# Rework of the last ten graphs: PSUM bank assignment and the tail instruction order on all compute engines

A Trainium2 kernel in raw Bass, reviewed for correctness before it was run.

## The reference

~~~python
import numpy as np
import jax
import jax.numpy as jnp
def _softmax(x, axis=-1):
    return jax.nn.softmax(x, axis=axis)
def _gelu(x):
    return jax.nn.gelu(x, approximate=True)
def _silu(x):
    return jax.nn.silu(x)
def _sigmoid(x):
    return jax.nn.sigmoid(x)
def _layernorm(x, axis=-1, eps=1e-05):
    m = jnp.mean(x, axis=axis, keepdims=True)
    v = jnp.var(x, axis=axis, keepdims=True)
    return (x - m) / jnp.sqrt(v + eps)
def _scatter_add(tgt, idx, src, axis=0):
    return tgt.at[idx].add(src)
def _segment_sum(src, seg, n):
    return jax.ops.segment_sum(src, seg, n)
kernel_name = 'mk_adj_resnorm_d1_adj_r2_a13a8f'
def setup_inputs(seed: int=0):
    np.random.seed(seed)
    _w = jnp.asarray
    def _rec_inputs():
        import jax
        import jax.numpy as jnp
        _gk = jax.random.key(seed)
        x = -0.0001538 + 1 * jax.random.normal(jax.random.fold_in(_gk, 1), (128, 128, 384), jnp.float32)
        _a = jax.random.bernoulli(jax.random.fold_in(_gk, 2), 0.0625, (128, 128, 128))
        _a = jnp.logical_or(_a, jnp.swapaxes(_a, -1, -2))
        _a = jnp.logical_or(_a, jnp.eye(128, dtype=bool))
        _af = _a.astype(jnp.float32)
        _af = _af * jax.random.uniform(jax.random.fold_in(_gk, 3), (128, 128, 128), jnp.float32, 0.05, 4.42607)
        adj = _af
        return (x, adj)
    x, adj = _rec_inputs()
    def _L0_gnn_setup():
        import jax, jax.numpy as jnp
        import numpy as np
        NUM_HEADS = 12
        HIDDEN = 384
        HEAD = HIDDEN // NUM_HEADS
        SCALE = HIDDEN ** (-0.5)
        key = jax.random.key(seed)
        ks = jax.random.split(key, 8)
        B, N = (16, 256)
        std = HIDDEN ** (-0.5)
        return {'x': jax.random.normal(ks[0], (B, N, HIDDEN), dtype=jnp.float32), 'encoding_bias': jax.random.normal(ks[1], (B, N, N), dtype=jnp.float32), 'Wq': jax.random.normal(ks[2], (HIDDEN, HIDDEN), dtype=jnp.float32) * std, 'Wk': jax.random.normal(ks[3], (HIDDEN, HIDDEN), dtype=jnp.float32) * std, 'Wv': jax.random.normal(ks[4], (HIDDEN, HIDDEN), dtype=jnp.float32) * std, 'bv': jax.random.normal(ks[5], (HIDDEN,), dtype=jnp.float32) * 0.01, 'Wo': jax.random.normal(ks[6], (HIDDEN, HIDDEN), dtype=jnp.float32) * std, 'bo': jax.random.normal(ks[7], (HIDDEN,), dtype=jnp.float32) * 0.01}
    _L0_gnn_all = _L0_gnn_setup()
    _L0_gnn_in = {k: v for k, v in _L0_gnn_all.items() if k in ('Wq', 'Wk', 'Wv', 'bv', 'Wo', 'bo')}
    del _L0_gnn_all
    return {'x': x, 'adj': adj, 'L0_gnn_Wq': _L0_gnn_in['Wq'], 'L0_gnn_Wk': _L0_gnn_in['Wk'], 'L0_gnn_Wv': _L0_gnn_in['Wv'], 'L0_gnn_bv': _L0_gnn_in['bv'], 'L0_gnn_Wo': _L0_gnn_in['Wo'], 'L0_gnn_bo': _L0_gnn_in['bo']}
def reference(x, adj, L0_gnn_Wq, L0_gnn_Wk, L0_gnn_Wv, L0_gnn_bv, L0_gnn_Wo, L0_gnn_bo):
    import jax
    import jax.numpy as jnp
    def _L0_gnn_ref(x, encoding_bias, Wq, Wk, Wv, bv, Wo, bo):
        import jax, jax.numpy as jnp
        import numpy as np
        NUM_HEADS = 12
        HIDDEN = 384
        HEAD = HIDDEN // NUM_HEADS
        SCALE = HIDDEN ** (-0.5)
        B, N, _ = x.shape
        q = (x @ Wq.T).reshape(B, N, NUM_HEADS, HEAD)
        k = (x @ Wk.T).reshape(B, N, NUM_HEADS, HEAD)
        v = (x @ Wv.T + bv).reshape(B, N, NUM_HEADS, HEAD)
        a = jnp.einsum('bnhd,bmhd->bhnm', q, k) * SCALE + encoding_bias[:, None, :, :]
        pad_mask = jnp.all(a == 0, axis=-1)
        a = jnp.where(pad_mask[..., None], -jnp.inf, a)
        a = jax.nn.softmax(a, axis=-1)
        a = jnp.nan_to_num(a)
        o = jnp.einsum('bhnm,bmhd->bnhd', a, v).reshape(B, N, HIDDEN)
        return o @ Wo.T + bo
    x = _layernorm(x + _L0_gnn_ref(x, adj, L0_gnn_Wq, L0_gnn_Wk, L0_gnn_Wv, L0_gnn_bv, L0_gnn_Wo, L0_gnn_bo), axis=-1)
    return x
_drawn_inputs = setup_inputs
def setup_inputs(seed=0):
    import zlib
    import numpy as np
    out = dict(_drawn_inputs(seed))
    spreads = {}
    factors = {'L0_gnn_bv': 5.273, 'L0_gnn_bo': 5.82}
    for name, (base, spread) in spreads.items():
        noise = np.random.default_rng([zlib.crc32(name.encode()), seed]).standard_normal(out[name].shape)
        drawn = base * np.exp(spread * noise) if base else spread * noise
        out[name] = jnp.asarray(drawn.astype(out[name].dtype))
    for name, factor in factors.items():
        out[name] = (out[name] * factor).astype(out[name].dtype)
    return out
~~~

## The kernel before

This version passed the check below.

~~~python
import concourse.bass as bass
from concourse import mybir
from contextlib import ExitStack
BATCH, N, HIDDEN, HEADS = 128, 128, 384, 12
HEAD = HIDDEN // HEADS
P = 128
CHUNKS = HIDDEN // P
ROWS = P // HEAD
QUAD = 4
QUADS = BATCH // QUAD
TOK = QUAD * N
QK = 2 * CHUNKS
HALF = HEADS // 2
SCALE = float(HIDDEN) ** -0.5
EPS = 1e-5
WARM_UP = 30
BIG = 3.0e38
LN_STEPS = 3
TAIL_BANK = (1, 0, 0, 1)
W_PARTS = ([(slice(k * P, (k + 1) * P), SCALE) for k in range(CHUNKS)] +
           [(slice(i * HIDDEN, (i + 1) * HIDDEN), 1.0) for i in range(1, 4)])
MASK_STEPS = 6
PAIR = 2 * N
PAIR_QUADS = (QUADS - 1,)
LAST = QUADS - 1
TAIL = BATCH - 10
def pair_blocks(n):
    return 2 * (n % CHUNKS), 2 * (n % CHUNKS) + 1
def pair_tokens(n):
    return slice(PAIR * (n // CHUNKS), PAIR * (n // CHUNKS + 1))
def home(t):
    return 0 if t <= TAIL else TAIL_BANK[t % QUAD]
def in_spare(t):
    return t <= TAIL and t % 2 == 0
def attention_kernel(nc, x, xT, adj, wq_t, wk_t, wv_t, wo_t, bv, bo, out):
    f32 = mybir.dt.float32
    f32r = mybir.dt.float32r
    ACT = mybir.ActivationFunctionType
    ALU = mybir.AluOpType
    AX = mybir.AxisListType
    ctx = ExitStack()
    with ctx:
        def sb(name, shape, dt=f32):
            return ctx.enter_context(nc.sbuf_tensor(name, shape, dt))
        def bank(name):
            return ctx.enter_context(nc.psum_tensor(name, [P, 512], f32))
        def sem(name):
            return ctx.enter_context(nc.semaphore(name))
        x_sb = [sb(f"x_sb{p}", [P, QUAD, HIDDEN]) for p in range(2)]
        adj_sb = [sb(f"adj_sb{p}", [P, QUAD, N]) for p in range(2)]
        xT_raw = sb("xT_raw", [P, CHUNKS, TOK])
        xT_hi = [sb(f"xT_hi{p}", [P, CHUNKS, TOK], f32r) for p in range(2)]
        xT_lo = [sb(f"xT_lo{p}", [P, CHUNKS, TOK], f32r) for p in range(2)]
        qkT = [sb(f"qkT{p}", [P, QK, TOK]) for p in range(2)]
        v_sb = [sb(f"v_sb{p}", [P, QUAD, HIDDEN]) for p in range(2)]
        neg_a = [sb(f"neg_a{p}", [P, HEADS, N]) for p in range(2)]
        neg_max = [sb(f"neg_max{p}", [P, HEADS]) for p in range(2)]
        row_sum = [sb(f"row_sum{p}", [P, HEADS]) for p in range(2)]
        probs = [sb(f"probs{p}", [P, HEADS, N]) for p in range(2)]
        fold = sb("fold", [P, HEADS, N // 2])
        neg_sum = sb("neg_sum", [P, HEADS])
        live = sb("live", [P, HEADS])
        inv_sum = sb("inv_sum", [P, HEADS])
        row_scale = sb("row_scale", [P, HEADS])
        pT = [sb(f"pT{p}", [P, HEADS, N]) for p in range(2)]
        oT_hi = sb("oT_hi", [P, CHUNKS, N], f32r)
        oT_lo = sb("oT_lo", [P, CHUNKS, N], f32r)
        y_sb = sb("y_sb", [P, HIDDEN])
        stats = sb("stats", [P, 6])
        mean_var = sb("mean_var", [P, 2])
        var_eps = sb("var_eps", [P, 1])
        minus_half = sb("minus_half", [P, 1])
        inv_std = sb("inv_std", [P, 1])
        out_sb = sb("out_sb", [P, QUAD, HIDDEN])
        w_raw = sb("w_raw", [P, CHUNKS, 4 * HIDDEN])
        w_hi = sb("w_hi", [P, CHUNKS, 4 * HIDDEN], f32r)
        w_lo = sb("w_lo", [P, CHUNKS, 4 * HIDDEN], f32r)
        bv_sb = sb("bv_sb", [P, HIDDEN])
        bo_sb = sb("bo_sb", [P, HIDDEN])
        ident = sb("ident", [P, P])
        score_bank = ctx.enter_context(nc.psum_tensor("score_bank", [P, ROWS, 512], f32))
        spare = score_bank[:, 0:CHUNKS, HIDDEN:512]
        pT_bank = [bank(f"pT_bank{i}") for i in range(2)]
        turn_bank = [bank(f"turn_bank{i}") for i in range(2)]
        w_loaded = [sem(f"w_loaded_{name}") for name in "qkvo"]
        b_loaded = sem("b_loaded")
        xT_loaded = sem("xT_loaded")
        x_loaded = [sem(f"x_loaded{p}") for p in range(2)]
        adj_loaded = [sem(f"adj_loaded{p}") for p in range(2)]
        out_stored = [sem(f"out_stored{b}") for b in range(QUAD)]
        ident_steps = sem("ident_steps")
        w_hi_done = sem("w_hi_done")
        w_lo_done = sem("w_lo_done")
        xT_hi_done = sem("xT_hi_done")
        xT_lo_done = sem("xT_lo_done")
        qk_psum = sem("qk_psum")
        qk_done = sem("qk_done")
        v_psum = sem("v_psum")
        v_done = sem("v_done")
        scores_psum = sem("scores_psum")
        neg_a_done = sem("neg_a_done")
        exp_done = sem("exp_done")
        fold_done = sem("fold_done")
        mask_steps = sem("mask_steps")
        scale_done = sem("scale_done")
        probs_done = sem("probs_done")
        pT_psum = sem("pT_psum")
        pT_done = sem("pT_done")
        oT_psum = sem("oT_psum")
        oT_hi_done = sem("oT_hi_done")
        oT_lo_done = sem("oT_lo_done")
        y_psum = sem("y_psum")
        y_read = sem("y_read")
        ln_steps = sem("ln_steps")
        inv_std_done = sem("inv_std_done")
        out_done = sem("out_done")
        xb_done = sem("xb_done")
        block = ctx.enter_context(nc.Block())
        @block.sync
        def _(sp):
            for b in range(QUAD):
                sp.sem_inc(out_stored[b], 16)
            def load_x(q):
                sp.dma_start(x_sb[q % 2][:, :, :], x[bass.ds(QUAD * q, QUAD), :, :]
                             .rearrange("b n f -> n b f")).then_inc(x_loaded[q % 2], 16)
            def load_adj(q):
                sp.dma_start(adj_sb[q % 2][:, :, :], adj[bass.ds(QUAD * q, QUAD), :, :]
                             .rearrange("b n m -> n b m")).then_inc(adj_loaded[q % 2], 16)
            def load_xT(q):
                sp.dma_start(xT_raw[:, :, :], xT[bass.ds(q, 1), :, :, :]
                             .rearrange("q p c t -> p (q c) t")).then_inc(xT_loaded, 16)
            load_xT(0)
            for i, w in enumerate((wq_t, wk_t, wv_t, wo_t)):
                sp.dma_start(w_raw[:, :, i * HIDDEN:(i + 1) * HIDDEN],
                             w.rearrange("(c p) o -> p c o", p=P)).then_inc(w_loaded[i], 16)
            for vec, tile in ((bv, bv_sb), (bo, bo_sb)):
                sp.dma_start(tile[:, :], vec.rearrange("(a f) -> a f", a=1).broadcast_to([P, HIDDEN]))\
                  .then_inc(b_loaded, 16)
            load_adj(0)
            load_adj(1)
            sp.wait_ge(xT_lo_done, CHUNKS)
            load_xT(1)
            load_x(0)
            load_x(1)
            sp.wait_ge(xT_lo_done, 2 * CHUNKS)
            load_xT(2)
            for q in range(QUADS):
                for b in range(QUAD):
                    if b == 2 and q + 3 < QUADS:
                        sp.wait_ge(xT_lo_done, CHUNKS * (q + 3))
                        load_xT(q + 3)
                    sp.wait_ge(out_done, QUAD * q + b + 1)
                    sp.dma_start(out[bass.ds(QUAD * q + b, 1), :, :].rearrange("b n f -> n (b f)"),
                                 out_sb[:, b, :]).then_inc(out_stored[b], 16)
                    if b == 1 and q + 2 < QUADS:
                        sp.wait_ge(neg_a_done, 16 * q + 16)
                        load_adj(q + 2)
                if q + 2 < QUADS:
                    load_x(q + 2)
            for b in range(QUAD):
                sp.wait_ge(out_stored[b], 16 * (QUADS + 1))
        @block.tensor
        def _(pe):
            def split_product(dst, stat_hi, stat_lo, mov_hi, mov_lo):
                for c in range(CHUNKS):
                    nc.tensor.matmul(dst, stat_hi(c), mov_hi(c), start=(c == 0), stop=False)
                    nc.tensor.matmul(dst, stat_hi(c), mov_lo(c), start=False, stop=False)
                    last = nc.tensor.matmul(dst, stat_lo(c), mov_hi(c), start=False, stop=(c == CHUNKS - 1))
                return last
            def project_qk(q, n, turn):
                p = q % 2
                if q not in PAIR_QUADS:
                    split_product(turn_bank[turn][:, :],
                                  lambda c: w_hi[:, c, n * P:(n + 1) * P], lambda c: w_lo[:, c, n * P:(n + 1) * P],
                                  lambda c: xT_hi[p][:, c, :], lambda c: xT_lo[p][:, c, :]).then_inc(qk_psum, 1)
                    return
                tok = pair_tokens(n)
                for i, k in enumerate(pair_blocks(n)):
                    last = split_product(turn_bank[turn][:, i * PAIR:(i + 1) * PAIR],
                                         lambda c: w_hi[:, c, k * P:(k + 1) * P],
                                         lambda c: w_lo[:, c, k * P:(k + 1) * P],
                                         lambda c: xT_hi[p][:, c, tok], lambda c: xT_lo[p][:, c, tok])
                last.then_inc(qk_psum, 1)
            def project_v(t, turn):
                p, tok = (t // QUAD) % 2, slice((t % QUAD) * N, (t % QUAD + 1) * N)
                split_product(turn_bank[turn][:, 0:HIDDEN],
                              lambda c: xT_hi[p][:, c, tok], lambda c: xT_lo[p][:, c, tok],
                              lambda c: w_hi[:, c, 2 * HIDDEN:3 * HIDDEN],
                              lambda c: w_lo[:, c, 2 * HIDDEN:3 * HIDDEN]).then_inc(v_psum, 1)
            def scores(t):
                p, tok = (t // QUAD) % 2, slice((t % QUAD) * N, (t % QUAD + 1) * N)
                if t > 0:
                    pe.wait_ge(neg_a_done, 4 * t)
                for c in range(CHUNKS):
                    for r in range(ROWS):
                        row = slice(HEAD * r, HEAD * (r + 1))
                        last = nc.tensor.matmul(score_bank[:, r, c * N:(c + 1) * N], qkT[p][row, c, tok],
                                                qkT[p][row, CHUNKS + c, tok], start=True, stop=True)
                        if c == CHUNKS - 1:
                            last.then_inc(scores_psum, 1)
            def transpose_probs(t, pair):
                pe.wait_ge(probs_done, 2 * t + pair + 1)
                for r in range(2):
                    trio = 2 * pair + r
                    if pair == 1:
                        pe.wait_ge(pT_done, 4 * t + r + 1)
                    for c in range(CHUNKS):
                        last = nc.tensor.transpose(pT_bank[r][:, c * N:(c + 1) * N],
                                                   probs[t % 2][:, 3 * trio + c, :], ident[:, :])
                    last.then_inc(pT_psum, 1)
            def attend(t):
                p, b = (t // QUAD) % 2, t % QUAD
                pe.wait_ge(v_done, t + 1)
                pe.wait_ge(pT_done, 4 * t + 4)
                if in_spare(t):
                    pe.wait_ge(neg_a_done, 4 * (t + 2))
                for c in range(CHUNKS):
                    for r in range(ROWS):
                        h, part = ROWS * c + r, slice(HEAD * r, HEAD * (r + 1))
                        if in_spare(t):
                            dst = score_bank[part, c, HIDDEN:512]
                        else:
                            dst = turn_bank[home(t)][part, c * N:(c + 1) * N]
                        last = nc.tensor.matmul(dst, v_sb[p][:, b, HEAD * h:HEAD * (h + 1)],
                                                pT[t % 2][:, CHUNKS * r + c, :], start=True, stop=True)
                last.then_inc(oT_psum, 1)
            def project_out(t):
                pe.wait_ge(oT_lo_done, t + 1)
                split_product(turn_bank[home(t)][:, 0:HIDDEN],
                              lambda c: oT_hi[:, c, :], lambda c: oT_lo[:, c, :],
                              lambda c: w_hi[:, c, 3 * HIDDEN:4 * HIDDEN],
                              lambda c: w_lo[:, c, 3 * HIDDEN:4 * HIDDEN]).then_inc(y_psum, 1)
            def wait_y_read(t):
                pe.wait_ge(y_read, t + 2)
            def first_half(q):
                t, kn = QUAD * q, QK * (q + 1)
                if q > 0:
                    wait_y_read(t - 2)
                    attend(t - 1)
                attend(t)
                scores(t + 2)
                transpose_probs(t + 1, 0)
                pe.wait_ge(qk_done, kn + 3)
                project_v(t + 2, 1)
                if q > 0:
                    project_out(t - 1)
                transpose_probs(t + 1, 1)
                pe.wait_ge(v_done, t + 3)
                project_v(t + 3, 1)
                wait_y_read(t - 1)
                project_qk(q + 1, 3, 0)
                pe.wait_ge(oT_lo_done, t + 1)
                scores(t + 3)
                transpose_probs(t + 2, 0)
                pe.wait_ge(v_done, t + 4)
                project_qk(q + 1, 4, 1)
                pe.wait_ge(qk_done, kn + 4)
                project_out(t)
                transpose_probs(t + 2, 1)
                pe.wait_ge(qk_done, kn + 5)
                project_qk(q + 1, 5, 1)
            def second_half(q):
                t, kn, ka = QUAD * q, QK * (q + 1), QK * (q + 2)
                wait_y_read(t)
                attend(t + 1)
                attend(t + 2)
                pe.wait_ge(qk_done, kn + 6)
                scores(t + 4)
                transpose_probs(t + 3, 0)
                project_v(t + 4, 1)
                project_out(t + 1)
                transpose_probs(t + 3, 1)
                pe.wait_ge(v_done, t + 5)
                project_v(t + 5, 1)
                pe.wait_ge(xT_lo_done, CHUNKS * (q + 3))
                wait_y_read(t + 1)
                project_qk(q + 2, 0, 0)
                pe.wait_ge(oT_lo_done, t + 3)
                scores(t + 5)
                transpose_probs(t + 4, 0)
                pe.wait_ge(v_done, t + 6)
                project_qk(q + 2, 1, 1)
                pe.wait_ge(qk_done, ka + 1)
                project_out(t + 2)
                transpose_probs(t + 4, 1)
                pe.wait_ge(qk_done, ka + 2)
                project_qk(q + 2, 2, 1)
            def last_graphs():
                t, k = TAIL, QK * LAST
                wait_y_read(t - 2)
                attend(t - 1)
                attend(t)
                pe.wait_ge(qk_done, k)
                scores(t + 2)
                transpose_probs(t + 1, 0)
                project_v(t + 2, 1)
                project_out(t - 1)
                transpose_probs(t + 1, 1)
                pe.wait_ge(v_done, t + 3)
                project_v(t + 3, 1)
                wait_y_read(t - 1)
                project_out(t)
                pe.wait_ge(v_done, t + 4)
                attend(t + 1)
                pe.wait_ge(oT_lo_done, t + 1)
                scores(t + 3)
                transpose_probs(t + 2, 0)
                pe.wait_ge(xT_lo_done, CHUNKS * QUADS)
                wait_y_read(t)
                project_qk(LAST, 0, 0)
                project_out(t + 1)
                transpose_probs(t + 2, 1)
                wait_y_read(t + 1)
                attend(t + 2)
                scores(t + 4)
                transpose_probs(t + 3, 0)
                pe.wait_ge(qk_done, k + 1)
                project_v(t + 4, 0)
                project_out(t + 2)
                transpose_probs(t + 3, 1)
                pe.wait_ge(v_done, t + 5)
                project_qk(LAST, 1, 0)
                pe.wait_ge(qk_done, k + 2)
                attend(t + 3)
                scores(t + 5)
                transpose_probs(t + 4, 0)
                wait_y_read(t + 2)
                project_v(t + 5, 1)
                project_out(t + 3)
                transpose_probs(t + 4, 1)
                pe.wait_ge(v_done, t + 6)
                project_qk(LAST, 2, 1)
                wait_y_read(t + 3)
                attend(t + 4)
                pe.wait_ge(qk_done, k + 3)
                scores(t + 6)
                transpose_probs(t + 5, 0)
                project_v(t + 6, 1)
                project_out(t + 4)
                transpose_probs(t + 5, 1)
                pe.wait_ge(v_done, t + 7)
                project_qk(LAST, 3, 1)
                pe.wait_ge(qk_done, k + 4)
                attend(t + 5)
                scores(t + 7)
                transpose_probs(t + 6, 0)
                wait_y_read(t + 4)
                project_qk(LAST, 4, 0)
                project_out(t + 5)
                transpose_probs(t + 6, 1)
                pe.wait_ge(qk_done, k + 5)
                project_qk(LAST, 5, 0)
                pe.wait_ge(qk_done, k + 6)
                scores(t + 8)
                wait_y_read(t + 5)
                attend(t + 6)
                transpose_probs(t + 7, 0)
                project_v(t + 7, 0)
                project_out(t + 6)
                transpose_probs(t + 7, 1)
                scores(t + 9)
                attend(t + 7)
                transpose_probs(t + 8, 0)
                wait_y_read(t + 6)
                project_v(t + 8, 1)
                project_out(t + 7)
                transpose_probs(t + 8, 1)
                wait_y_read(t + 7)
                attend(t + 8)
                transpose_probs(t + 9, 0)
                project_v(t + 9, 1)
                project_out(t + 8)
                transpose_probs(t + 9, 1)
                attend(t + 9)
                project_out(t + 9)
            pe.wait_ge(ident_steps, 2)
            for _ in range(WARM_UP):
                nc.tensor.transpose(turn_bank[0][:, 0:P], ident[:, :], ident[:, :])
            pe.wait_ge(xT_lo_done, CHUNKS)
            for k in range(QK):
                if k <= CHUNKS:
                    pe.wait_ge(w_lo_done, k + 1)
                if k >= 2:
                    pe.wait_ge(qk_done, k - 1)
                project_qk(0, k, k % 2)
            pe.wait_ge(qk_done, QK)
            scores(0)
            pe.wait_ge(w_lo_done, len(W_PARTS))
            project_v(0, 0)
            project_v(1, 1)
            scores(1)
            pe.wait_ge(xT_lo_done, 2 * CHUNKS)
            pe.wait_ge(v_done, 2)
            project_qk(1, 0, 1)
            project_qk(1, 1, 0)
            pe.wait_ge(qk_done, QK + 1)
            project_qk(1, 2, 1)
            transpose_probs(0, 0)
            transpose_probs(0, 1)
            pe.wait_ge(qk_done, QK + 2)
            for q in range(LAST - 2):
                first_half(q)
                second_half(q)
            first_half(LAST - 2)
            last_graphs()
        @block.scalar
        def _(act):
            def keep_xT_hi(q, c):
                act.wait_ge(xT_loaded, 16 * q + 16)
                nc.scalar.activation(xT_hi[q % 2][:, c, :], xT_raw[:, c, :], ACT.Copy).then_inc(xT_hi_done, 1)
            def keep_w_hi(part):
                cols, factor = W_PARTS[part]
                act.wait_ge(w_loaded[cols.start // HIDDEN], 16)
                nc.scalar.activation(w_hi[:, :, cols], w_raw[:, :, cols], ACT.Copy, scale=factor)\
                    .then_inc(w_hi_done, 1)
            def keep_qk(q, n, turn):
                act.wait_ge(qk_psum, QK * q + n + 1)
                if q not in PAIR_QUADS:
                    nc.scalar.activation(qkT[q % 2][:, n, :], turn_bank[turn][:, :], ACT.Copy)\
                        .then_inc(qk_done, 1)
                    return
                blocks = pair_blocks(n)
                nc.scalar.activation(qkT[q % 2][:, blocks[0]:blocks[1] + 1, pair_tokens(n)],
                                     turn_bank[turn][:, :].rearrange("p (k n) -> p k n", k=2), ACT.Copy)\
                    .then_inc(qk_done, 1)
            def exp_trio(t, trio):
                act.wait_ge(neg_a_done, 4 * t + trio + 1)
                for u in range(CHUNKS * trio, CHUNKS * (trio + 1)):
                    last = nc.scalar.activation(probs[t % 2][:, u, :], neg_a[t % 2][:, u, :], ACT.Exp,
                                                bias=neg_max[t % 2][:, u:u + 1], scale=-1.0,
                                                accum_out=row_sum[t % 2][:, u:u + 1])
                last.then_inc(exp_done, 1)
            def keep_pT(t, trio):
                act.wait_ge(pT_psum, 4 * t + trio + 1)
                nc.scalar.activation(pT[t % 2][:, CHUNKS * trio:CHUNKS * (trio + 1), :],
                                     pT_bank[trio % 2][:, 0:HIDDEN].rearrange("p (c n) -> p c n", c=CHUNKS),
                                     ACT.Copy).then_inc(pT_done, 1)
            def keep_oT_hi(t):
                act.wait_ge(oT_psum, t + 1)
                act.wait_ge(y_psum, t)
                if in_spare(t):
                    act.wait_ge(neg_a_done, 4 * (t + 3))
                src = spare if in_spare(t) else turn_bank[home(t)][:, 0:HIDDEN].rearrange("p (c n) -> p c n", c=CHUNKS)
                nc.scalar.activation(oT_hi[:, :, :], src, ACT.Copy).then_inc(oT_hi_done, 1)
            def graph(t):
                q, b = t // QUAD, t % QUAD
                turn = 1 - home(t)
                has_after = q + 2 < QUADS
                more, more2 = t + 1 < BATCH, t + 2 < BATCH
                tail = t >= TAIL
                if t > TAIL:
                    keep_oT_hi(t)
                elif t > 0 and t % 2 == 0:
                    keep_oT_hi(t - 1)
                if b == 1 and not tail:
                    keep_qk(q + 1, 3, 0)
                if b == 3 and not tail:
                    keep_qk(q + 2, 0, 0)
                if more:
                    keep_pT(t + 1, 0)
                    keep_pT(t + 1, 1)
                if more2:
                    exp_trio(t + 2, 0)
                    exp_trio(t + 2, 1)
                if b == 1 and not tail:
                    keep_qk(q + 1, 4, 1)
                if b == 3 and not tail:
                    keep_qk(q + 2, 1, 1)
                if t == TAIL + 1:
                    keep_qk(LAST, 0, turn)
                if t == TAIL + 5:
                    keep_qk(LAST, 4, turn)
                if more2:
                    exp_trio(t + 2, 2)
                if more:
                    keep_pT(t + 1, 2)
                    keep_pT(t + 1, 3)
                if in_spare(t):
                    keep_oT_hi(t)
                if more2:
                    exp_trio(t + 2, 3)
                if b == 0 and has_after:
                    act.wait_ge(v_psum, t + 4)
                    keep_xT_hi(q + 2, 0)
                    keep_xT_hi(q + 2, 1)
                if b == 1 and not tail:
                    keep_qk(q + 1, 5, 1)
                if b == 3 and not tail:
                    keep_qk(q + 2, 2, 1)
                if t == TAIL + 2:
                    keep_qk(LAST, 1, turn)
                if t == TAIL + 3:
                    keep_qk(LAST, 2, turn)
                if t == TAIL + 4:
                    keep_qk(LAST, 3, turn)
                if t == TAIL + 5:
                    keep_qk(LAST, 5, turn)
                if b == 1 and has_after:
                    keep_xT_hi(q + 2, 2)
            for c in range(CHUNKS):
                keep_xT_hi(0, c)
            for part in range(4):
                keep_w_hi(part)
            for k in range(QK):
                keep_qk(0, k, k % 2)
                if k < 2:
                    keep_w_hi(4 + k)
                if k >= CHUNKS:
                    keep_xT_hi(1, k - CHUNKS)
            for trio in range(4):
                exp_trio(0, trio)
            keep_qk(1, 0, 1)
            for trio in range(2):
                exp_trio(1, trio)
            keep_qk(1, 1, 0)
            keep_pT(0, 0)
            keep_pT(0, 1)
            keep_qk(1, 2, 1)
            keep_pT(0, 2)
            keep_pT(0, 3)
            for trio in range(2, 4):
                exp_trio(1, trio)
            for t in range(BATCH):
                graph(t)
        @block.vector
        def _(dve):
            def keep_xT_lo(q, c):
                dve.wait_ge(xT_hi_done, CHUNKS * q + c + 1)
                nc.vector.tensor_tensor(xT_lo[q % 2][:, c, :], xT_raw[:, c, :],
                                        xT_hi[q % 2][:, c, :].bitcast(f32), ALU.subtract).then_inc(xT_lo_done, 1)
            def keep_w_lo(part):
                dve.wait_ge(w_hi_done, part + 1)
                cols, factor = W_PARTS[part]
                nc.vector.scalar_tensor_tensor(out=w_lo[:, :, cols], in0=w_raw[:, :, cols],
                                               scalar=factor,
                                               in1=w_hi[:, :, cols].bitcast(f32), op0=ALU.mult,
                                               op1=ALU.subtract).then_inc(w_lo_done, 1)
            def keep_v(t, turn):
                dve.wait_ge(v_psum, t + 1)
                nc.vector.tensor_tensor(v_sb[(t // QUAD) % 2][:, t % QUAD, :], turn_bank[turn][:, 0:HIDDEN],
                                        bv_sb[:, :], ALU.add).then_inc(v_done, 1)
            def bias_trio(t, trio):
                q, b = t // QUAD, t % QUAD
                if b == 0 and trio == 0:
                    dve.wait_ge(adj_loaded[q % 2], 16 * (q // 2 + 1))
                dve.wait_ge(scores_psum, 4 * t + trio + 1)
                for c in range(CHUNKS):
                    u = CHUNKS * trio + c
                    last = nc.vector.tensor_tensor_reduce(
                        out=neg_a[t % 2][:, u, :], in0=score_bank[:, trio, c * N:(c + 1) * N],
                        in1=adj_sb[q % 2][:, b, :], scale=-1.0, scalar=BIG, op0=ALU.add, op1=ALU.min,
                        accum_out=neg_max[t % 2][:, u:u + 1])
                last.then_inc(neg_a_done, 1)
            def mask_sum(t, half):
                u = slice(HALF * half, HALF * (half + 1))
                dve.wait_ge(fold_done, 2 * t + half + 1)
                nc.vector.tensor_reduce(neg_sum[:, u], fold[:, u, :], AX.X, ALU.add).then_inc(mask_steps, 1)
            def mask_reciprocal(t, half):
                u = slice(HALF * half, HALF * (half + 1))
                dve.wait_ge(exp_done, 4 * t + 2 * half + 2)
                nc.vector.reciprocal(inv_sum[:, u], row_sum[t % 2][:, u]).then_inc(mask_steps, 1)
            def mask_live(t, half):
                u = slice(HALF * half, HALF * (half + 1))
                dve.wait_ge(mask_steps, MASK_STEPS * t + 3 * half + 1)
                nc.vector.tensor_tensor(live[:, u], neg_max[t % 2][:, u], neg_sum[:, u],
                                        ALU.logical_or).then_inc(mask_steps, 1)
            def mask_scale(t, half):
                u = slice(HALF * half, HALF * (half + 1))
                dve.wait_ge(mask_steps, MASK_STEPS * t + 3 * half + 3)
                nc.vector.tensor_tensor(row_scale[:, u], live[:, u], inv_sum[:, u], ALU.mult)\
                    .then_inc(scale_done, 1)
            def mask_half(t, half):
                for step in (mask_sum, mask_reciprocal, mask_live, mask_scale):
                    step(t, half)
            def keep_oT_lo(t):
                dve.wait_ge(oT_hi_done, t + 1)
                src = spare if in_spare(t) else turn_bank[home(t)][:, 0:HIDDEN].rearrange("p (c n) -> p c n", c=CHUNKS)
                nc.vector.tensor_tensor(oT_lo[:, :, :], src, oT_hi[:, :, :].bitcast(f32), ALU.subtract)\
                    .then_inc(oT_lo_done, 1)
            def residual(t):
                dve.wait_ge(xb_done, t + 1)
                dve.wait_ge(y_psum, t + 1)
                nc.vector.tensor_tensor(y_sb[:, :], turn_bank[home(t)][:, 0:HIDDEN],
                                        x_sb[(t // QUAD) % 2][:, t % QUAD, :], ALU.add).then_inc(y_read, 1)
            def statistics(t):
                dve.wait_ge(y_read, t + 2)
                nc.vector.bn_stats(stats[:, :], y_sb[:, :]).then_inc(ln_steps, 1)
            def mean_variance(t):
                dve.wait_ge(ln_steps, LN_STEPS * t + 1)
                nc.vector.bn_aggr(mean_var[:, :], stats[:, :]).then_inc(ln_steps, 1)
            def add_eps(t):
                dve.wait_ge(ln_steps, LN_STEPS * t + 2)
                nc.vector.tensor_scalar(var_eps[:, :], mean_var[:, 1:2], EPS, None, ALU.add)\
                    .then_inc(ln_steps, 1)
            def normalise(t):
                dve.wait_ge(inv_std_done, t + 1)
                dve.wait_ge(out_stored[t % QUAD], 16 * (t // QUAD) + 16)
                nc.vector.tensor_scalar(out_sb[:, t % QUAD, :], y_sb[:, :], mean_var[:, 0:1], inv_std[:, 0:1],
                                        ALU.subtract, ALU.mult).then_inc(out_done, 1)
            def graph(t):
                q, b = t // QUAD, t % QUAD
                turn = 1 - home(t)
                has_after = q + 2 < QUADS
                more2 = t + 2 < BATCH
                bias_first = TAIL + 6 <= t < BATCH - 2
                g = t if t > TAIL else t - 1
                if g >= 0 and not in_spare(g) and not bias_first:
                    keep_oT_lo(g)
                if more2:
                    for trio in range(4):
                        bias_trio(t + 2, trio)
                if bias_first:
                    keep_oT_lo(g)
                if b == 1 and has_after:
                    keep_xT_lo(q + 2, 0)
                if b == 2 and has_after:
                    keep_xT_lo(q + 2, 2)
                if b % 2 == 0 and t <= TAIL:
                    keep_v(t + 2, turn)
                if TAIL + 2 <= t <= TAIL + 4:
                    keep_v(t + 2, turn)
                if TAIL + 6 <= t < BATCH - 1:
                    keep_v(t + 1, turn)
                if more2:
                    mask_half(t + 2, 0)
                if g >= 0:
                    residual(g)
                    statistics(g)
                    mean_variance(g)
                    add_eps(g)
                if b == 1 and has_after:
                    keep_xT_lo(q + 2, 1)
                if in_spare(t):
                    keep_oT_lo(t)
                if b % 2 == 0 and t <= TAIL:
                    keep_v(t + 3, turn)
                if g >= 0:
                    normalise(g)
                if more2:
                    mask_half(t + 2, 1)
                if t == TAIL:
                    residual(t)
                    statistics(t)
                    mean_variance(t)
                    add_eps(t)
                    normalise(t)
            dve.sem_inc(y_read, 1)
            for c in range(CHUNKS):
                keep_xT_lo(0, c)
            for part in range(len(W_PARTS)):
                keep_w_lo(part)
            for c in range(CHUNKS):
                keep_xT_lo(1, c)
            dve.wait_ge(b_loaded, 32)
            for trio in range(4):
                bias_trio(0, trio)
            keep_v(0, 0)
            keep_v(1, 1)
            mask_half(0, 0)
            for trio in range(4):
                bias_trio(1, trio)
            mask_half(0, 1)
            mask_half(1, 0)
            mask_half(1, 1)
            for t in range(BATCH):
                graph(t)
        @block.gpsimd
        def _(pool):
            def add_bo(t):
                q = t // QUAD
                if t % QUAD == 0:
                    pool.wait_ge(x_loaded[q % 2], 16 * (q // 2 + 1))
                nc.gpsimd.tensor_tensor(x_sb[q % 2][:, t % QUAD, :], x_sb[q % 2][:, t % QUAD, :], bo_sb[:, :],
                                        ALU.add).then_inc(xb_done, 1)
            def fold_half(t, half):
                u = slice(HALF * half, HALF * (half + 1))
                pool.wait_ge(neg_a_done, 4 * t + 2 * half + 2)
                nc.gpsimd.tensor_tensor(fold[:, u, :], neg_a[t % 2][:, u, 0:N // 2],
                                        neg_a[t % 2][:, u, N // 2:N], ALU.add).then_inc(fold_done, 1)
            def scale_half(t, half):
                u = slice(HALF * half, HALF * (half + 1))
                pool.wait_ge(scale_done, 2 * t + half + 1)
                nc.gpsimd.tensor_tensor(probs[t % 2][:, u, :], probs[t % 2][:, u, :],
                                        row_scale[:, u].unsqueeze(2).broadcast_to([P, HALF, N]),
                                        ALU.mult).then_inc(probs_done, 1)
            def inverse_std(t):
                pool.wait_ge(ln_steps, LN_STEPS * t + 3)
                nc.gpsimd.tensor_tensor(inv_std[:, :], var_eps[:, :], minus_half[:, :], ALU.pow)\
                    .then_inc(inv_std_done, 1)
            def graph(t):
                g = t if t > TAIL else t - 1
                if t + 2 < BATCH:
                    fold_half(t + 2, 0)
                    fold_half(t + 2, 1)
                    scale_half(t + 2, 0)
                if g >= 0:
                    inverse_std(g)
                    if g + 1 < BATCH:
                        add_bo(g + 1)
                if t + 2 < BATCH:
                    scale_half(t + 2, 1)
                if t == TAIL:
                    inverse_std(t)
                    add_bo(t + 1)
            nc.gpsimd.memset(ident[:, :], 0.0).then_inc(ident_steps, 1)
            pool.wait_ge(ident_steps, 1)
            nc.gpsimd.affine_select(out=ident[:, :], in_=ident[:, :], compare_op=ALU.not_equal, fill=1.0,
                                    base=0, pattern=[[-1, P]], channel_multiplier=1).then_inc(ident_steps, 1)
            nc.gpsimd.memset(minus_half[:, :], -0.5).then_inc(ident_steps, 1)
            pool.wait_ge(ident_steps, 3)
            pool.wait_ge(b_loaded, 32)
            add_bo(0)
            for t in range(2):
                for half in range(2):
                    fold_half(t, half)
                for half in range(2):
                    scale_half(t, half)
            for t in range(BATCH):
                graph(t)
_OUT = "out_dram"
def kernel(x, adj, L0_gnn_Wq, L0_gnn_Wk, L0_gnn_Wv, L0_gnn_bv, L0_gnn_Wo, L0_gnn_bo):
    import numpy as np
    import concourse.bacc as bacc
    from concourse.bass_utils import run_bass_kernel_spmd
    x_quads = np.asarray(x).reshape(QUADS, QUAD, N, CHUNKS, P)
    arrays = {
        "x_dram": np.ascontiguousarray(x),
        "xT_dram": np.ascontiguousarray(x_quads.transpose(0, 4, 3, 1, 2)).reshape(QUADS, P, CHUNKS, TOK),
        "adj_dram": np.ascontiguousarray(adj),
        "wq_t_dram": np.ascontiguousarray(np.asarray(L0_gnn_Wq).T),
        "wk_t_dram": np.ascontiguousarray(np.asarray(L0_gnn_Wk).T),
        "wv_t_dram": np.ascontiguousarray(np.asarray(L0_gnn_Wv).T),
        "wo_t_dram": np.ascontiguousarray(np.asarray(L0_gnn_Wo).T),
        "bv_dram": np.ascontiguousarray(L0_gnn_bv), "bo_dram": np.ascontiguousarray(L0_gnn_bo),
    }
    nc = bacc.Bacc("TRN2", target_bir_lowering=False, num_devices=1)
    args = [nc.dram_tensor(name, a.shape, mybir.dt.from_np(a.dtype), kind="ExternalInput").ap()
            for name, a in arrays.items()]
    out = nc.dram_tensor(_OUT, (BATCH, N, HIDDEN), mybir.dt.float32, kind="ExternalOutput").ap()
    attention_kernel(nc, *args, out)
    r = run_bass_kernel_spmd(nc, [arrays], core_ids=[0])
    return r.results[0][_OUT]
~~~

## The change

The tail now keeps one fixed bank split. Attention output and output projection use `turn_bank[0]`, Q/K and V projections use `turn_bank[1]`, and only graph 127 moves to bank 1 so that it can overlap graph 126. Vector and GpSimd get dedicated `last_graphs` for the final three graphs. These bring the last bias and softmax work forward and postpone normalisation and a scale step, to shorten the drain. The arithmetic is unchanged.

~~~diff
--- before.py
+++ after.py
@@ -15,9 +15,8 @@
 EPS = 1e-5
 WARM_UP = 30
 BIG = 3.0e38
 LN_STEPS = 3
-TAIL_BANK = (1, 0, 0, 1)
 W_PARTS = ([(slice(k * P, (k + 1) * P), SCALE) for k in range(CHUNKS)] +
            [(slice(i * HIDDEN, (i + 1) * HIDDEN), 1.0) for i in range(1, 4)])
 MASK_STEPS = 6
 PAIR = 2 * N
@@ -28,9 +27,9 @@
     return 2 * (n % CHUNKS), 2 * (n % CHUNKS) + 1
 def pair_tokens(n):
     return slice(PAIR * (n // CHUNKS), PAIR * (n // CHUNKS + 1))
 def home(t):
-    return 0 if t <= TAIL else TAIL_BANK[t % QUAD]
+    return 1 if t == BATCH - 1 else 0
 def in_spare(t):
     return t <= TAIL and t % 2 == 0
 def attention_kernel(nc, x, xT, adj, wq_t, wk_t, wv_t, wo_t, bv, bo, out):
     f32 = mybir.dt.float32
@@ -299,79 +298,64 @@
                 pe.wait_ge(v_done, t + 3)
                 project_v(t + 3, 1)
                 wait_y_read(t - 1)
                 project_out(t)
-                pe.wait_ge(v_done, t + 4)
-                attend(t + 1)
                 pe.wait_ge(oT_lo_done, t + 1)
                 scores(t + 3)
+                wait_y_read(t)
+                attend(t + 1)
                 transpose_probs(t + 2, 0)
                 pe.wait_ge(xT_lo_done, CHUNKS * QUADS)
-                wait_y_read(t)
-                project_qk(LAST, 0, 0)
+                pe.wait_ge(v_done, t + 4)
+                project_qk(LAST, 0, 1)
                 project_out(t + 1)
                 transpose_probs(t + 2, 1)
-                wait_y_read(t + 1)
-                attend(t + 2)
-                scores(t + 4)
-                transpose_probs(t + 3, 0)
-                pe.wait_ge(qk_done, k + 1)
-                project_v(t + 4, 0)
-                project_out(t + 2)
-                transpose_probs(t + 3, 1)
-                pe.wait_ge(v_done, t + 5)
-                project_qk(LAST, 1, 0)
-                pe.wait_ge(qk_done, k + 2)
-                attend(t + 3)
-                scores(t + 5)
-                transpose_probs(t + 4, 0)
-                wait_y_read(t + 2)
-                project_v(t + 5, 1)
-                project_out(t + 3)
-                transpose_probs(t + 4, 1)
-                pe.wait_ge(v_done, t + 6)
-                project_qk(LAST, 2, 1)
-                wait_y_read(t + 3)
-                attend(t + 4)
-                pe.wait_ge(qk_done, k + 3)
-                scores(t + 6)
-                transpose_probs(t + 5, 0)
-                project_v(t + 6, 1)
-                project_out(t + 4)
-                transpose_probs(t + 5, 1)
-                pe.wait_ge(v_done, t + 7)
-                project_qk(LAST, 3, 1)
-                pe.wait_ge(qk_done, k + 4)
+                for i in range(2, 5):
+                    wait_y_read(t + i - 1)
+                    attend(t + i)
+                    if i == 4:
+                        pe.wait_ge(qk_done, k + 3)
+                    scores(t + i + 2)
+                    transpose_probs(t + i + 1, 0)
+                    pe.wait_ge(qk_done, k + i - 1)
+                    project_v(t + i + 2, 1)
+                    project_out(t + i)
+                    transpose_probs(t + i + 1, 1)
+                    pe.wait_ge(v_done, t + i + 3)
+                    project_qk(LAST, i - 1, 1)
+                wait_y_read(t + 4)
                 attend(t + 5)
                 scores(t + 7)
                 transpose_probs(t + 6, 0)
-                wait_y_read(t + 4)
-                project_qk(LAST, 4, 0)
+                pe.wait_ge(qk_done, k + 4)
+                project_qk(LAST, 4, 1)
                 project_out(t + 5)
                 transpose_probs(t + 6, 1)
                 pe.wait_ge(qk_done, k + 5)
-                project_qk(LAST, 5, 0)
+                project_qk(LAST, 5, 1)
                 pe.wait_ge(qk_done, k + 6)
                 scores(t + 8)
                 wait_y_read(t + 5)
                 attend(t + 6)
                 transpose_probs(t + 7, 0)
-                project_v(t + 7, 0)
+                project_v(t + 7, 1)
                 project_out(t + 6)
                 transpose_probs(t + 7, 1)
                 scores(t + 9)
+                wait_y_read(t + 6)
                 attend(t + 7)
                 transpose_probs(t + 8, 0)
-                wait_y_read(t + 6)
+                pe.wait_ge(v_done, t + 8)
                 project_v(t + 8, 1)
                 project_out(t + 7)
                 transpose_probs(t + 8, 1)
+                pe.wait_ge(v_done, t + 9)
+                project_v(t + 9, 1)
                 wait_y_read(t + 7)
                 attend(t + 8)
                 transpose_probs(t + 9, 0)
-                project_v(t + 9, 1)
+                transpose_probs(t + 9, 1)
                 project_out(t + 8)
-                transpose_probs(t + 9, 1)
                 attend(t + 9)
                 project_out(t + 9)
             pe.wait_ge(ident_steps, 2)
             for _ in range(WARM_UP):
@@ -443,9 +427,8 @@
                 src = spare if in_spare(t) else turn_bank[home(t)][:, 0:HIDDEN].rearrange("p (c n) -> p c n", c=CHUNKS)
                 nc.scalar.activation(oT_hi[:, :, :], src, ACT.Copy).then_inc(oT_hi_done, 1)
             def graph(t):
                 q, b = t // QUAD, t % QUAD
-                turn = 1 - home(t)
                 has_after = q + 2 < QUADS
                 more, more2 = t + 1 < BATCH, t + 2 < BATCH
                 tail = t >= TAIL
                 if t > TAIL:
@@ -466,19 +449,21 @@
                     keep_qk(q + 1, 4, 1)
                 if b == 3 and not tail:
                     keep_qk(q + 2, 1, 1)
                 if t == TAIL + 1:
-                    keep_qk(LAST, 0, turn)
+                    keep_qk(LAST, 0, 1)
                 if t == TAIL + 5:
-                    keep_qk(LAST, 4, turn)
+                    keep_qk(LAST, 4, 1)
                 if more2:
                     exp_trio(t + 2, 2)
+                if t == BATCH - 3:
+                    exp_trio(t + 2, 3)
                 if more:
                     keep_pT(t + 1, 2)
                     keep_pT(t + 1, 3)
                 if in_spare(t):
                     keep_oT_hi(t)
-                if more2:
+                if t < BATCH - 3:
                     exp_trio(t + 2, 3)
                 if b == 0 and has_after:
                     act.wait_ge(v_psum, t + 4)
                     keep_xT_hi(q + 2, 0)
@@ -487,15 +472,15 @@
                     keep_qk(q + 1, 5, 1)
                 if b == 3 and not tail:
                     keep_qk(q + 2, 2, 1)
                 if t == TAIL + 2:
-                    keep_qk(LAST, 1, turn)
+                    keep_qk(LAST, 1, 1)
                 if t == TAIL + 3:
-                    keep_qk(LAST, 2, turn)
+                    keep_qk(LAST, 2, 1)
                 if t == TAIL + 4:
-                    keep_qk(LAST, 3, turn)
+                    keep_qk(LAST, 3, 1)
                 if t == TAIL + 5:
-                    keep_qk(LAST, 5, turn)
+                    keep_qk(LAST, 5, 1)
                 if b == 1 and has_after:
                     keep_xT_hi(q + 2, 2)
             for c in range(CHUNKS):
                 keep_xT_hi(0, c)
@@ -596,55 +581,74 @@
                 dve.wait_ge(inv_std_done, t + 1)
                 dve.wait_ge(out_stored[t % QUAD], 16 * (t // QUAD) + 16)
                 nc.vector.tensor_scalar(out_sb[:, t % QUAD, :], y_sb[:, :], mean_var[:, 0:1], inv_std[:, 0:1],
                                         ALU.subtract, ALU.mult).then_inc(out_done, 1)
+            def norm_steps(t):
+                residual(t)
+                statistics(t)
+                mean_variance(t)
+                add_eps(t)
             def graph(t):
                 q, b = t // QUAD, t % QUAD
-                turn = 1 - home(t)
                 has_after = q + 2 < QUADS
-                more2 = t + 2 < BATCH
-                bias_first = TAIL + 6 <= t < BATCH - 2
+                bias_first = t in (TAIL + 1, TAIL + 6)
                 g = t if t > TAIL else t - 1
                 if g >= 0 and not in_spare(g) and not bias_first:
                     keep_oT_lo(g)
-                if more2:
-                    for trio in range(4):
-                        bias_trio(t + 2, trio)
+                for trio in range(4):
+                    bias_trio(t + 2, trio)
                 if bias_first:
                     keep_oT_lo(g)
+                if t == TAIL + 1:
+                    normalise(TAIL)
                 if b == 1 and has_after:
                     keep_xT_lo(q + 2, 0)
                 if b == 2 and has_after:
                     keep_xT_lo(q + 2, 2)
                 if b % 2 == 0 and t <= TAIL:
-                    keep_v(t + 2, turn)
+                    keep_v(t + 2, 1)
                 if TAIL + 2 <= t <= TAIL + 4:
-                    keep_v(t + 2, turn)
-                if TAIL + 6 <= t < BATCH - 1:
-                    keep_v(t + 1, turn)
-                if more2:
-                    mask_half(t + 2, 0)
+                    keep_v(t + 2, 1)
+                if t == TAIL + 6:
+                    keep_v(t + 1, 1)
+                mask_half(t + 2, 0)
                 if g >= 0:
-                    residual(g)
-                    statistics(g)
-                    mean_variance(g)
-                    add_eps(g)
+                    norm_steps(g)
                 if b == 1 and has_after:
                     keep_xT_lo(q + 2, 1)
                 if in_spare(t):
                     keep_oT_lo(t)
                 if b % 2 == 0 and t <= TAIL:
-                    keep_v(t + 3, turn)
-                if g >= 0:
-                    normalise(g)
-                if more2:
+                    keep_v(t + 3, 1)
+                if t < TAIL + 6:
+                    if g >= 0:
+                        normalise(g)
                     mask_half(t + 2, 1)
                 if t == TAIL:
-                    residual(t)
-                    statistics(t)
-                    mean_variance(t)
-                    add_eps(t)
-                    normalise(t)
+                    norm_steps(t)
+            def last_graphs():
+                t = BATCH - 3
+                mask_sum(t + 1, 1)
+                for trio in range(4):
+                    bias_trio(t + 2, trio)
+                for step in (mask_reciprocal, mask_live, mask_scale):
+                    step(t + 1, 1)
+                keep_oT_lo(t)
+                keep_v(t + 1, 1)
+                mask_half(t + 2, 0)
+                normalise(t - 1)
+                dve.wait_ge(out_done, t)
+                norm_steps(t)
+                keep_v(t + 2, 1)
+                mask_half(t + 2, 1)
+                normalise(t)
+                keep_oT_lo(t + 1)
+                norm_steps(t + 1)
+                keep_oT_lo(t + 2)
+                normalise(t + 1)
+                dve.wait_ge(out_done, t + 2)
+                norm_steps(t + 2)
+                normalise(t + 2)
             dve.sem_inc(y_read, 1)
             for c in range(CHUNKS):
                 keep_xT_lo(0, c)
             for part in range(len(W_PARTS)):
@@ -661,10 +665,11 @@
                 bias_trio(1, trio)
             mask_half(0, 1)
             mask_half(1, 0)
             mask_half(1, 1)
-            for t in range(BATCH):
+            for t in range(BATCH - 3):
                 graph(t)
+            last_graphs()
         @block.gpsimd
         def _(pool):
             def add_bo(t):
                 q = t // QUAD
@@ -688,21 +693,32 @@
                 nc.gpsimd.tensor_tensor(inv_std[:, :], var_eps[:, :], minus_half[:, :], ALU.pow)\
                     .then_inc(inv_std_done, 1)
             def graph(t):
                 g = t if t > TAIL else t - 1
-                if t + 2 < BATCH:
-                    fold_half(t + 2, 0)
-                    fold_half(t + 2, 1)
-                    scale_half(t + 2, 0)
+                fold_half(t + 2, 0)
+                fold_half(t + 2, 1)
+                scale_half(t + 2, 0)
                 if g >= 0:
                     inverse_std(g)
-                    if g + 1 < BATCH:
-                        add_bo(g + 1)
-                if t + 2 < BATCH:
+                    add_bo(g + 1)
+                if t < BATCH - 4:
                     scale_half(t + 2, 1)
                 if t == TAIL:
                     inverse_std(t)
                     add_bo(t + 1)
+            def last_graphs():
+                t = BATCH - 3
+                fold_half(t + 2, 0)
+                pool.wait_ge(mask_steps, MASK_STEPS * (t + 1) + 4)
+                fold_half(t + 2, 1)
+                scale_half(t + 1, 1)
+                scale_half(t + 2, 0)
+                inverse_std(t)
+                scale_half(t + 2, 1)
+                add_bo(t + 1)
+                inverse_std(t + 1)
+                add_bo(t + 2)
+                inverse_std(t + 2)
             nc.gpsimd.memset(ident[:, :], 0.0).then_inc(ident_steps, 1)
             pool.wait_ge(ident_steps, 1)
             nc.gpsimd.affine_select(out=ident[:, :], in_=ident[:, :], compare_op=ALU.not_equal, fill=1.0,
                                     base=0, pattern=[[-1, P]], channel_multiplier=1).then_inc(ident_steps, 1)
@@ -714,10 +730,11 @@
                 for half in range(2):
                     fold_half(t, half)
                 for half in range(2):
                     scale_half(t, half)
-            for t in range(BATCH):
+            for t in range(BATCH - 3):
                 graph(t)
+            last_graphs()
 _OUT = "out_dram"
 def kernel(x, adj, L0_gnn_Wq, L0_gnn_Wk, L0_gnn_Wv, L0_gnn_bv, L0_gnn_Wo, L0_gnn_bo):
     import numpy as np
     import concourse.bacc as bacc
~~~

## The check

The check is the build for the chip, then a run in the instruction-level simulator with its race detector on. The run must end, and the outputs must be finite and agree with the reference within bounds. The ways it can end:

A. it passes
B. a data race: two accesses to the same memory (SBUF, PSUM or DRAM) that nothing orders, a PSUM bank conflict among them
C. a semaphore race: a wait that different increments can meet, or an increment or clear that is not ordered with a wait and can change what the wait sees
D. deadlock or hang: instructions wait on each other for ever, whether the build finds the cycle, the simulator stops, or the run times out
E. NaN or inf turns up in an output or on the way
F. wrong values: finite, but they differ from the reference by more than the check allows
G. a read of memory that was never written or still holds another tile's data, or an access out of bounds
H. the build refuses the kernel: no space, an operand or instruction that the hardware rules do not allow, or a check of the builder such as low-precision accumulation
I. the chip stops the program with an error

## The review, before the run

Constants: TAIL=118, BATCH-3=125, LAST=31, k=186.

**Bank 1.** The tail order is v120, v121, qk0, v122, qk1, v123, qk2, v124, qk3, qk4, qk5, v125, v126, v127, attend(127).
- Each entry waits for the previous evacuation: `v_done` 121 and 122, then `qk_done` 187, `v_done` 123, `qk_done` 188, `v_done` 124, `qk_done` 189, `v_done` 125, `qk_done` 190, 191 and 192, and `v_done` 126, 127 and 128.
- Every `keep_qk(LAST, n, 1)` and `keep_v(..., 1)` reads the bank PE wrote. No use of the deleted `turn` local remains.

**Bank 0.** Each `attend(t)` from 119 to 126 follows `wait_y_read(t-1)`. `project_out` waits `oT_lo_done`, and `residual` waits `y_psum`. Scalar reads before Vector through `oT_hi_done`. The Trainium skill's PSUM page makes same-bank access by two engines an error, and none remains unordered here. Graph 127 uses bank 1 only after `v_done >= 128`.

**pT_bank.** `transpose_probs(t+1, 0)` has no `pT_done` wait of its own and relies on an earlier `attend(t)`, which waits `4*t+4`. That order holds for all t from 118 to 126, including the moved `attend(t + 1)`, which is still ahead of `transpose_probs(t + 2, 0)`.

**Spare columns.** `scores(121)` still follows `oT_lo_done >= 119`.

**Counts.**
- Vector runs `graph` through t=124, then `last_graphs`. `keep_v`, `keep_oT_lo`, `residual` and `normalise` each cover every index once, in order.
- `mask_steps` reaches 759 after `mask_half(126,0)`. The separated `mask_sum(126,1)` makes it 760, which matches GpSimd's `MASK_STEPS * (t + 1) + 4`.
- GpSimd's `probs_done` order stays (126,0), (126,1), (127,0), (127,1).

**Fold.** `fold_half(127,0)` follows `scale_half(126,0)`, which follows `mask_scale(126,0)`, so the first half has been read. The second half has the explicit `mask_steps` wait.

**row_scale, least trusted.** `scale_half(126,1)` now runs after both `fold_half(127, ·)`, so `fold_done` no longer protects `row_scale[:, 6:12]` from `mask_scale(127,1)`.
- Another chain covers it: `scale_half(126,1)` raises `probs_done` to 254.
- PE waits for that in `transpose_probs(126,1)`, then issues `project_v(127)`.
- Vector's `keep_v(127)` waits `v_psum` 128 and precedes `mask_half(127,1)`.
- The first half is covered because `fold_half(127,0)` follows `scale_half(126,0)` on GpSimd.

**y_sb, mean_var, var_eps, inv_std (single buffers).**
- `residual(119)` follows `normalise(118)` with `mask_half(121,0)` between them. Vector waits on its own `mask_sum` completion there.
- `residual(125)` and `residual(127)` have `out_done` waits of 125 and 127, exactly the counts after `normalise(124)` and `normalise(126)`.
- `residual(126)` has no such wait, but `keep_oT_lo(126)` follows `normalise(125)` and feeds `project_out(126)`, whose `y_psum` it awaits.
- `add_eps` always follows the previous `normalise`, which waited for GpSimd's read of `var_eps`. `inverse_std(t)` waits `ln_steps` issued after `normalise(t-1)`.

**Deadlock.**
- `scores(124)` waits `qk_done` 189. Scalar supplies it at the end of graph 121, needing only `transpose_probs(122,1)` and qk2, both already issued.
- `exp_trio(127,3)`, placed before `keep_pT(126,2)`, needs `bias_trio(127)`. That needs `scores(127)`, which PE issues before `transpose_probs(126,0)`.
- `scale_half(127,1)` sits behind `inverse_std(125)`. That needs `project_out(125)`, which is earlier on PE than `transpose_probs(127,1)`.
- `add_bo(126)` follows `scale_half(127,1)`, and `residual(126)` waits for it only after `mask_half(127,1)`. `add_bo(127)` follows `inverse_std(126)`, which needs nothing from `residual(127)`.
- SP has `load_x(31)` after `normalise(119)` and `load_adj(31)` after `normalise(117)`, both early enough.

**Other buffers.** `pT`, `probs`, `neg_a`, `row_sum`, `v_sb` and the paired `qkT` halves keep their two-graph or two-quad distance. Shapes, dtypes and formulas do not change, and nothing is read before it is written.

Chances: A 90%, B 5%, C 1%, D 2%, E 0.3%, F 1%, G 0.3%, H 0.3%, I 0.1%.

Forecast: A

## The result

The version passed the check.

## An earlier try

An earlier version of this change failed with a data race:

~~~text
RaceCondition: Single-core race (core 0)
WRITE(fold) without proper synchronization with prior op READ(fold) which is DVE instruction #5062, but this WRITE is only synchronized with DVE instructions through #5061.
Prior Instruction I-21279 : DVE TensorReduce wait:S[fold_done]>=254 out=[dt.float32@neg_sum_set+6:[[12, 128], [1, 6]]] in=[dt.float32@fold_set+384:[[768, 128], [64, 6], [1, 64]]] op=AluOpType.add axis=AxisListType.X  update:S[mask_steps]++1
Current Instruction I-22786 :  PL TensorTensor wait:S[neg_a_done]>=512 out=[dt.float32@fold_set+384:[[768, 128], [1, 384]]] in=[dt.float32@neg_a1_set+768:[[1536, 128], [128, 6], [1, 64]], dt.float32@neg_a1_set+832:[[1536, 128], [128, 6], [1, 64]]] op=AluOpType.add  update:S[fold_done]++1
~~~

From that version to this one:

~~~diff
--- before.py
+++ after.py
@@ -627,13 +627,16 @@
                     norm_steps(t)
             def last_graphs():
                 t = BATCH - 3
+                mask_sum(t + 1, 1)
                 for trio in range(4):
                     bias_trio(t + 2, trio)
-                mask_half(t + 1, 1)
+                for step in (mask_reciprocal, mask_live, mask_scale):
+                    step(t + 1, 1)
                 keep_oT_lo(t)
-                normalise(t - 1)
                 keep_v(t + 1, 1)
                 mask_half(t + 2, 0)
+                normalise(t - 1)
+                dve.wait_ge(out_done, t)
                 norm_steps(t)
                 keep_v(t + 2, 1)
                 mask_half(t + 2, 1)
@@ -642,6 +645,7 @@
                 norm_steps(t + 1)
                 keep_oT_lo(t + 2)
                 normalise(t + 1)
+                dve.wait_ge(out_done, t + 2)
                 norm_steps(t + 2)
                 normalise(t + 2)
             dve.sem_inc(y_read, 1)
@@ -704,6 +708,7 @@
             def last_graphs():
                 t = BATCH - 3
                 fold_half(t + 2, 0)
+                pool.wait_ge(mask_steps, MASK_STEPS * (t + 1) + 4)
                 fold_half(t + 2, 1)
                 scale_half(t + 1, 1)
                 scale_half(t + 2, 0)
~~~

## Which parts matter

Each of these was run through the same check:

- the change without its part at lines 19 to 343 (from `TAIL_BANK = (1, 0, 0, 1)`) of the kernel before: failed with a data race ("PsumBankConflict: PSUM bank conflict (core 0): Activation READ(turn_bank1) and the earlier DVE READ(turn_bank1) both use PSUM bank 7, partitions 0-31, and nothing orders them: the earlier instruction is DVE instruction #4834 and engine Activation is only synchronized with DVE instructions through #4821. Two engines may not access one 2048-byte PSUM bank within the same 32-partition quadrant at the same time, reads included and whether or not their bytes overlap (here partitions 0-127 on DVE and 0-127 on Activation): the bank is one single-ported RAM per ")
- the change without its part at lines 347 to 364 (from `wait_y_read(t + 4)`) of the kernel before: failed with a data race ("PsumBankConflict: PSUM bank conflict (core 0): PE WRITE(turn_bank0) and the earlier Activation READ(turn_bank0) both use PSUM bank 6, partitions 0-31, and nothing orders them: the earlier instruction is Activation instruction #2412 and engine PE is only synchronized with Activation instructions through #2407. Two engines may not access one 2048-byte PSUM bank within the same 32-partition quadrant at the same time, reads included and whether or not their bytes overlap (here partitions 0-127 on Activation and 0-127 on PE): the bank is one single-ported RAM")

## Why

**`fold`, second half.** The earlier try decides this one.
- The late write waits `neg_a_done>=512`, which is 4·127+2+2, so it is `fold_half(127, 1)`.
- The read waits `fold_done>=254`, which is 2·126+1+1, so it is `mask_sum(126, 1)`. Offset 384 is 6·64, the second half of `fold`.
- In that try, `mask_half(t + 1, 1)` came straight after the four `bias_trio(t + 2, trio)`. The last bias instruction raises `neg_a_done` to 512, and the reduce follows it. This matches "#5062" against "through #5061".
- In the main loop GpSimd runs `scale_half(t+1, 1)` before the next folds, so `scale_done` covered the read. The tail moves `scale_half(t + 1, 1)` behind both folds and loses that cover.
- The passing version hoists `mask_sum(t + 1, 1)` above the bias work. It also adds `pool.wait_ge(mask_steps, MASK_STEPS * (t + 1) + 4)`, which is 760. Each half adds three to `mask_steps`, so 756+3+1 is exactly that reduce.
- By reading, either repair alone orders the pair. Neither alone was run.

**PSUM banks.** One table and three engines must agree on them. Now `home(t)` is 0 up to graph 126, and every tail Q/K or V projection uses bank 1.
- Without the part from `TAIL_BANK` through the first half of the tensor-engine order, Scalar and Vector collide on `turn_bank1`. Those engines already name bank 1 for projections, while the old table still puts some attention outputs there.
- Without the part from the old `wait_y_read(t + 4)` onward, the old `project_qk(LAST, 4, 0)` stands between `attend(t + 5)` and `project_out(t + 5)`. By then the new `home(123)` has put that attention output in bank 0.
- The report "PE WRITE(turn_bank0)" against "Activation READ(turn_bank0)" fits `keep_oT_hi(123)`. After `keep_pT(123, 3)`, the last Scalar work that PE had waited for, come three exponentials, one `keep_qk`, then this read. That is five steps, as from #2407 to #2412 if only these operations are numbered.
- In the passing version this projection goes to bank 1 behind `pe.wait_ge(qk_done, k + 4)`.
- Graph 127 may use bank 1 because `attend` waits `v_done` 128, the last evacuation there.

**`row_scale`, second half.** `scale_half(126, 1)` raises `probs_done` to 254. `transpose_probs(t + 8, 1)` waits for that, and `project_v(t + 9, 1)` comes after it. `keep_v(t + 2, 1)` waits `v_psum` 128 and precedes `mask_half(t + 2, 1)`. Moving that `keep_v` below the mask would remove this chain (not run).

**`y_sb`.** `normalise(t - 1)` now stands directly before `norm_steps(t)`, so `dve.wait_ge(out_done, t)` asks for 125, the count after graph 124. The wait for 127 does the same for the last graph. For graph 126, `keep_oT_lo(t + 1)` follows `normalise(t)` and feeds the projection that `residual` awaits. No run removes either `out_done` wait from this version; the earlier try had neither, and its report is about `fold`.

**Progress.** `exp_trio(127, 3)`, moved ahead of `keep_pT(126, 2)`, needs `scores(t + 9)`. PE issues that before `transpose_probs(t + 8, 0)`.

**Not settled.** No run leaves out the Scalar, Vector or GpSimd parts as a whole. The first report of the earlier try does not show whether other faults stood behind it.

## On a chip

No chip run is shown, so whether the new order shortens the drain is open. The Trainium skill's PSUM page measures overlap of two engines in one bank and 32-partition quadrant as a status error, mostly with wrong data, so the bank ordering that the simulator checked is what the chip needs too.

## The review in hindsight

The forecast was right. The deciding step was to treat GpSimd's new order as removing old protection. The review saw that "`scale_half(126,1)` now runs after both `fold_half(127, ·)`". It found separate cover for each buffer: the `mask_steps` wait of 760 for `fold`, and the chain through `probs_done`, `project_v` and `keep_v` for `row_scale`. The first is exactly where the earlier try failed. Its bank 1 sequence, counted entry by entry, and its bank 0 paragraph also cover the two banks on which the left-out runs break.

One deadlock line is thinner than it reads. It says Scalar reaches `qk_done` 189 "needing only `transpose_probs(122,1)` and qk2". Graph 121 on Scalar also runs `keep_oT_hi(121)` and the exponentials of graph 123, so it needs `attend(121)` and `scores(123)` as well. PE issues both before that wait, so the conclusion stands.

## What to carry to other kernels

When one engine's steps are moved past each other, list the buffers whose reuse was ordered only by the old position, and find the wait or chain of waits that orders each one now. A semaphore raised by an instruction just before a read does not cover that read, as the `fold` race showed. When PSUM banks are reassigned, change the bank table, the writer's order and the readers as one unit, since applying part of it gave bank conflicts here.
